# A change to a kernel

A Trainium2 kernel in Tile. Each change is traced through the code before it is run; then its result is given, and at the end why.

## The inputs

From the reference program:

~~~python
kernel_name = 'mk_hybrid_d1_jaxref_r4_6a0e86'
~~~

The reference program's inputs, by name, type and shape:

~~~text
L0_attn_a_x: float32 [4, 1024, 256]
L0_attn_a_w_qkv: float32 [768, 256]
L0_attn_a_w_gated: float32 [256, 256]
L0_attn_a_w_proj: float32 [256, 256]
L0_attn_a_gn_weight: float32 [256]
L0_attn_a_gn_bias: float32 [256]
L0_attn_b_time_maa_x: float32 [256]
L0_attn_b_time_maa_wkvrg: float32 [5, 256]
L0_attn_b_tm_w1: float32 [256, 160]
L0_attn_b_tm_w2: float32 [5, 32, 256]
L0_attn_b_time_decay: float32 [256]
L0_attn_b_td_w1: float32 [256, 64]
L0_attn_b_td_w2: float32 [64, 256]
L0_attn_b_time_faaaa: float32 [16, 16]
L0_attn_b_Wr: float32 [256, 256]
L0_attn_b_Wk: float32 [256, 256]
L0_attn_b_Wv: float32 [256, 256]
L0_attn_b_Wg: float32 [256, 256]
L0_attn_b_Wo: float32 [256, 256]
L0_attn_b_ln_w: float32 [256]
L0_attn_b_ln_b: float32 [256]
L0_ffn_Wg: float32 [8, 256]
L0_ffn_bg: float32 [8]
L0_ffn_w1: float32 [8, 512, 256]
L0_ffn_w2: float32 [8, 256, 256]
~~~

## The kernel

This version passes the check below. Parts that the changes do not touch are left out, as marked.

~~~python
from contextlib import ExitStack
import numpy as np
import concourse.bass as bass
import concourse.tile as tile
from concourse import mybir
from concourse.ap import dram_disjoint_views
from concourse._compat import with_exitstack
F32 = mybir.dt.float32
I32 = mybir.dt.int32
AF = mybir.ActivationFunctionType
ALU = mybir.AluOpType
AX = mybir.AxisListType
P = 128
B, T, C = 4, 1024, 256
KC = C // P
BLK = 512
NB = T // BLK
NT = BLK // P
H, D = 16, 16
GH = P // D
E = 8
DFF = 512
EPS = 1e-5
NEG = -3.0e38
GRP = 4
NBLK = B * NB
HB = NBLK // 2
HT = HB * NT
NSL = 2 * HT + E - 1
O_ID = 0
O_KEY = O_ID + P
O_TRI = O_KEY + E
O_ALL = O_TRI + P
O_STEP = O_ALL + P
O_CHAIN = O_STEP + HT
O_NUM = O_CHAIN + HT * E
N_KEEP = O_NUM + NSL
O_CAUSAL = 0
O_GAMMA = O_CAUSAL + P
O_PAR = O_GAMMA + KC * P
N_RET = O_PAR + 2
N_AVG = P
O_PICK = 0
O_SEL = O_PICK + 4 * P
O_SUM = O_SEL + 4 * 32
N_CORE = O_SUM + P
O_CEN = 0
O_VAR = O_CEN + P
O_REP = O_VAR + KC * 32
N_TAIL = O_REP + KC * P
A_RET = N_KEEP
A_AVG = A_RET + N_RET
A_CORE = A_AVG + N_AVG
A_TAIL = A_CORE + N_CORE
N_CONST = A_TAIL + N_TAIL
V_GNW, V_GNB, V_MAAX, V_MAA, V_DECAY, V_U, V_LNW, V_LNB = 0, 1, 2, 3, 8, 9, 10, 11
N_VEC = 12
# ... lines 58 to 82 left out
):
    nc = tc.nc
    mm = nc.tensor.matmul
    F = bass.MemoryType.PSUM
    def pool(name, side="left"):
        return tc.alloc_tile_pool(name=name, bufs=1, side=side, reuse_waits="tile")
    def banks(name):
        return tc.alloc_tile_pool(name=name, bufs=1, space=F, reuse_waits="tile")
    keep = pool("keep")
    small = tc.alloc_tile_pool(name="small", bufs=4)
    ps = banks("ps")
    def psum(shape, name, tag="mm"):
        t = ps.tile([P, 512], F32, name=name, tag=tag, bufs=3 if tag == "mm" else 1)
        n = int(np.prod(shape[1:]))
        if len(shape) == 2:
            return t[:, :n]
        return t[:, :n].rearrange("p (a b) -> p a b", b=shape[2])
    cst = keep.tile([P, N_KEEP], F32, name="cst")
    nc.sync.dma_start(out=cst, in_=consts[:, 0:N_KEEP])
    res = {}
    def load_x(b):
        for k in range(NB):
            r = keep.tile([P, NT, C], F32, name=f"res{b}_{k}", tag=f"res{b}_{k}")
            nc.sync.dma_start(
                out=r, in_=x[b, k * BLK : (k + 1) * BLK, :].rearrange("(i p) c -> p i c", p=P)
            )
            res[b * NB + k] = r
    load_x(0)
    vec = keep.tile([P, KC, N_VEC], F32, name="vec")
    nc.sync.dma_start(out=vec, in_=vecs.rearrange("p (k n) -> p k n", k=KC))
    ident = cst[:, O_ID : O_ID + P]
    key = cst[:, O_KEY : O_KEY + E].unsqueeze(1).to_broadcast([P, HT, E])
    before = cst[:, O_TRI : O_TRI + P]
    every = cst[:, O_ALL : O_ALL + P]
    steps = cst[:, O_STEP : O_STEP + HT].unsqueeze(1).to_broadcast([P, E, HT])
    chain = cst[:, O_CHAIN : O_CHAIN + HT * E]
    number = cst[:, O_NUM : O_NUM + NSL]
    mhalf = keep.tile([P, NT], F32, name="mhalf")
    nc.gpsimd.memset(mhalf, -0.5)
    def weight(src, name, where):
        n = src.shape[1]
        t = where.tile([P, KC, n], F32, name=name)
        nc.sync.dma_start(out=t, in_=src.rearrange("(k p) n -> p k n", p=P))
        return t
    def inv_sqrt(o, var, n, name, scale=1.0):
        t = small.tile([P, n], F32, name=name, tag=f"var{n}", bufs=2)
        nc.gpsimd.tensor_scalar(t, var, scale, EPS, ALU.mult, ALU.add)
        nc.gpsimd.tensor_tensor(o, t, mhalf[:, :n], ALU.pow)
    def stats_of(r, rstd, shift, who):
        mv = small.tile([P, NT, 2], F32, name=f"{who}mv", tag="mv")
        for i in range(NT):
            st = small.tile([P, 6], F32, name=f"{who}st", tag="st")
            nc.vector.bn_stats(st, r[:, i, :])
            nc.vector.bn_aggr(mv[:, i, :], st)
        inv_sqrt(rstd, mv[:, :, 1], NT, f"{who}ve")
        nc.gpsimd.tensor_scalar(shift, mv[:, :, 0], -1.0, None, ALU.mult)
        nc.gpsimd.tensor_tensor(shift, shift, rstd, ALU.mult)
    def across(xn, n, out, who):
        tp = psum([P, 2 * KC, P], f"{who}xtp").rearrange("p (i k) t -> p i k t", k=KC)
        for i in range(2):
            for k in range(KC):
                nc.tensor.transpose(tp[:, i, k, :], xn(2 * n + i)[:, k * P : (k + 1) * P], ident)
        nc.scalar.copy(out.rearrange("p k (i t) -> p i k t", i=2), tp)
    def project_part(zT, w, r, i, who):
        op = psum([P, 2, C], f"{who}op")
        for n in range(2):
            for c in range(KC):
                mm(op[:, n, :], lhsT=zT[:, c, (i + n) * P : (i + n + 1) * P], rhs=w[:, c, :],
                   start=(c == 0), stop=(c == KC - 1))
        nc.vector.tensor_add(r[:, i : i + 2, :], op, r[:, i : i + 2, :])
    def retention(pt, pa, wide, wqkv, wgate, wproj):
        CH = T // P
        N = B * CH
# ... lines 156 to 159 left out
        slots = []
        for n in range(3):
            t = pa.tile([P, H, 2 * D], F32, name=f"a_vz{n}")
            nc.gpsimd.memset(t, 0.0)
            slots.append(t)
        def normed(bk):
            r = res[bk]
            rstd = small.tile([P, NT], F32, name="a_rstd", tag="rstd")
            shift = small.tile([P, NT], F32, name="a_shift", tag="shift")
            stats_of(r, rstd, shift, "a_")
            xn = pa.tile([P, NT, C], F32, name="a_xn", tag="a_xn", bufs=1)
            for i in range(NT):
                nc.vector.tensor_scalar(
                    xn[:, i, :], r[:, i, :], rstd[:, i : i + 1], shift[:, i : i + 1],
                    ALU.mult, ALU.add,
                )
            xns[bk] = xn
            xT[bk] = pa.tile([P, KC, BLK], F32, name="a_xT", tag="a_xT", bufs=3)
        def turned(bk, n):
            across(lambda i: xns[bk][:, i, :], n, xT[bk][:, :, 2 * n * P : (2 * n + 2) * P], "a_")
        def gate(bk, m):
            if m == 0:
                gT[bk] = pt.tile([P, KC, BLK], F32, name="a_gT", tag="a_gT", bufs=4)
            gp = psum([P, BLK], "a_gp")
            for c in range(KC):
                mm(gp, lhsT=wgate[:, c, m * P : (m + 1) * P], rhs=xT[bk][:, c, :],
                   start=(c == 0), stop=(c == KC - 1))
            nc.scalar.activation(gT[bk][:, m, :], gp, AF.Silu)
        tabs = {}
        def table(i):
            tabs[i] = pa.tile([P, 2, 2 * C], F32, name="tab", tag="tab", bufs=3)
            n = 4 * C
            nc.sync.dma_start(
                out=tabs[i],
                in_=rope[:, (i % CH) * n : (i % CH + 1) * n].rearrange("p (s n) -> p s n", s=2),
            )
        def products(i):
# ... lines 197 to 205 left out
            t1 = qk[i] = pa.tile([P, 2 * C], F32, name="a_t1", tag="a_t1", bufs=3)
            t2 = pa.tile([P, 2 * C], F32, name="a_t2", tag="a_t2", bufs=2)
            nc.vector.tensor_mul(t1, qkp, tabs[i][:, 0, :])
            nc.vector.tensor_mul(t2[:, 0::2], qkp[:, 1::2], tabs[i][:, 1, 0::2])
            nc.vector.tensor_mul(t2[:, 1::2], qkp[:, 0::2], tabs[i][:, 1, 1::2])
            nc.gpsimd.tensor_add(t1, t1, t2)
            vz[i] = slots[i % 3]
            pairs = vz[i].rearrange("p (j e) d -> p j (e d)", e=2)
            for e in range(2):
                nc.scalar.copy(
                    pairs[:, :, 3 * e * D : (3 * e + 1) * D],
                    vp.rearrange("p (j e d) -> p j e d", e=2, d=D)[:, :, e, :],
                )
        def turn(i):
            tp = psum([P, 2 * KC, P], "a_tp")
            for j in range(2 * KC):
                nc.tensor.transpose(tp[:, j, :], qk[i][:, j * P : (j + 1) * P], ident)
            kT[i] = pa.tile([P, KC, P], F32, name="a_kT", tag="a_kT", bufs=2)
            qm[i] = pa.tile([P, KC, 2, P], F32, name="a_qm", tag="a_qm", bufs=2)
            qT[i] = pa.tile([P, KC, P], F32, name="a_qT", tag="a_qT", bufs=2)
            nc.scalar.copy(kT[i], tp[:, KC : 2 * KC, :])
            nc.scalar.activation(qm[i][:, :, 0, :], tp[:, 0:KC, :], AF.Copy, scale=even)
            nc.scalar.activation(qm[i][:, :, 1, :], tp[:, 0:KC, :], AF.Copy, scale=odd)
            nc.scalar.copy(qT[i], tp[:, 0:KC, :])
        def scores(i):
            sp = wide.tile([P, 4, 4, P], F32, name="a_sp", tag="a_sp")
            for g in range(KC):
                for j in range(4):
                    rows = slice(32 * j, 32 * j + 32)
                    mm(sp[:, j, 2 * g : 2 * g + 2, :], lhsT=kT[i][rows, g, :],
                       rhs=qm[i][rows, g, :, :], start=True, stop=True)
            pts[i] = pa.tile([P, 4, 4, P], F32, name="a_pt", tag="a_pt", bufs=1)
            nc.vector.tensor_mul(
                pts[i].rearrange("p j n t -> p (j n) t"), sp.rearrange("p j n t -> p (j n) t"),
                causal.unsqueeze(1).to_broadcast([P, 16, P]),
            )
        def results(i):
            b, ch = divmod(i, CH)
            if ch == 0:
                yT[b] = pt.tile([P, KC, T], F32, name="a_yT", tag="a_yT", bufs=2)
            old = state.get(i - 1) if ch else None
            yp = psum([P, KC, P], "a_yp", "yp")
            for g in range(KC):
                for n in range(3):
                    if n == 0 and old is None:
                        continue
                    for j in range(4):
                        part = slice(32 * j, 32 * j + 32)
                        mm(yp[part, g, :],
                           lhsT=old[:, g, part] if n == 0 else vz[i][:, GH * g + 2 * j + n - 1, :],
                           rhs=qT[i][:, g, :] if n == 0 else pts[i][:, j, 2 * g + n - 1, :],
                           start=(n == (old is None)), stop=(n == 2), skip_group_check=True)
            nc.scalar.copy(yT[b][:, :, ch * P : (ch + 1) * P], yp)
            if ch == CH - 1:
                return
            kv = psum([P, KC, P], "a_kv")
            for g in range(KC):
                v = vz[i][:, GH * g : GH * (g + 1), :].rearrange("p (j e) d -> p j (e d)", e=2)
                for e in range(2):
                    mm(kv[:, g, :].rearrange("p (j e d) -> p j e d", e=2, d=D)[:, :, e, :],
                       lhsT=qk[i][:, C + g * P : C + (g + 1) * P],
                       rhs=v[:, :, 3 * e * D : (3 * e + 1) * D], start=True, stop=True)
            new = pa.tile([P, KC, P], F32, name="a_state", tag="a_state", bufs=2)
            if old is None:
                nc.vector.tensor_mul(new, kv, gamma)
            else:
                ssum = pa.tile([P, KC, P], F32, name="a_ssum", tag="a_ssum", bufs=2)
                nc.vector.tensor_add(ssum, kv, old)
                nc.gpsimd.tensor_mul(new, ssum, gamma)
            state[i] = new
        def spread_in(b):
            st = small.tile([P, KC, NB, 6], F32, name="a_stats", tag="a_stats", bufs=2)
            mv = small.tile([P, KC, 2], F32, name="a_gmv", tag="a_gmv", bufs=2)
            for g in range(KC):
                for k in range(NB):
                    nc.vector.bn_stats(st[:, g, k, :], yT[b][:, g, k * BLK : (k + 1) * BLK])
                nc.vector.bn_aggr(mv[:, g, :], st[:, g, :, :])
            stats[b] = mv
        def mean_of(b):
            mv = stats[b]
            mp = psum([P, KC], "a_mp")
            mm(mp, lhsT=avg, rhs=mv[:, :, 0], start=True, stop=True)
            mean = small.tile([P, KC], F32, name="a_mean", tag="a_mean", bufs=2)
            nc.vector.tensor_copy(mean, mp)
            dev = small.tile([P, KC], F32, name="a_dev", tag="a_dev", bufs=2)
            nc.vector.tensor_sub(dev, mv[:, :, 0], mean)
            nc.vector.tensor_mul(dev, dev, dev)
            spread = small.tile([P, KC], F32, name="a_spread", tag="a_spread", bufs=2)
            nc.vector.tensor_add(spread, dev, mv[:, :, 1])
            norm[b] = (mean, spread)
        def scale_of(b):
            mean, spread = norm[b]
            vp = psum([P, KC], "a_varp")
            mm(vp, lhsT=avg, rhs=spread, start=True, stop=True)
            var = small.tile([P, KC], F32, name="a_var", tag="a_var", bufs=2)
            nc.vector.tensor_copy(var, vp)
            rstd = small.tile([P, KC], F32, name="a_rs", tag="a_rs", bufs=2)
            inv_sqrt(rstd, var, KC, "a_gve")
            scale = small.tile([P, KC], F32, name="a_scale", tag="a_scale", bufs=2)
            nc.vector.tensor_mul(scale, rstd, vec[:, :, V_GNW])
            shift = small.tile([P, KC], F32, name="a_shift", tag="a_shift", bufs=2)
            nc.vector.tensor_mul(shift, mean, scale)
            nc.vector.tensor_sub(shift, vec[:, :, V_GNB], shift)
            for k in range(NB):
                bk = b * NB + k
                for g in range(KC):
                    yn = pt.tile([P, BLK], F32, name="a_yn", tag="a_yn", bufs=2)
                    nc.scalar.activation(
                        yn, yT[b][:, g, k * BLK : (k + 1) * BLK], AF.Identity,
                        scale=scale[:, g : g + 1], bias=shift[:, g : g + 1],
                    )
                    nc.gpsimd.tensor_mul(gT[bk][:, g, :], yn, gT[bk][:, g, :])
        def plan(step, f, *a):
            fill[max(step, 0)].append((f, a))
# ... lines 320 to 333 left out
        def begin():
            table(0)
            table(1)
            normed(0)
            turned(0, 0)
            turned(0, 1)
            normed(1)
            products(0)
            products(1)
            turn(0)
        def rest(i):
            for f, a in fill[i]:
                f(*a)
# ... lines 347 to 361 left out
    class Half:
        def __init__(self, layer, half):
            self.layer, self.half = layer, half
            self.xg, self.yg, self.ev, self.xt, self.act, self.aT = {}, {}, {}, {}, {}, {}
            self.rows = {}
        def sm(self, shape, name, dt=F32, bufs=1):
            return ph.tile(shape, dt, name=name, tag=name, bufs=bufs)
        def block(self, n):
            if n == 0:
                self.logit = self.sm([P, HT, E], "m_logit")
                self.rstd = self.sm([P, HT], "m_rstd", bufs=2)
                self.shift = self.sm([P, HT], "m_shift", bufs=2)
            cols = slice(n * NT, (n + 1) * NT)
            stats_of(res[HB * self.half + n], self.rstd[:, cols], self.shift[:, cols], "m_")
        def normed(self, i, tag, bufs):
            xn = ph.tile([P, C], F32, name=tag, tag=tag, bufs=bufs)
            nc.scalar.activation(
                xn, res[HB * self.half + i // NT][:, i % NT, :], AF.Identity,
                scale=self.rstd[:, i : i + 1], bias=self.shift[:, i : i + 1],
            )
            return xn
        def logits(self, n):
            tT = ph.tile([P, KC, BLK], F32, name="m_tT", tag="m_tT", bufs=1)
# ... lines 385 to 395 left out
            )
        def route(self):
            if not hasattr(self, "pieces"):
                self.pieces = self.routing()
            next(self.pieces, None)
        def routing(self):
            sm, logit = self.sm, self.logit
            def wide(t):
                return t.unsqueeze(2).to_broadcast([P, HT, E])
# ... lines 405 to 438 left out
            mm(rp[:, 0, :], lhsT=before, rhs=both, start=True, stop=True)
            mm(rp[:, 1, :], lhsT=every, rhs=both, start=True, stop=True)
            yield
            cnt = sm([P, E, HT], "m_cnt")
            nc.vector.tensor_copy(cnt, rp[:, 1, :].rearrange("p (i e) -> p e i", e=E))
            run = sm([P, E, HT], "m_run")
            nc.vector.tensor_tensor_scan(
                run.rearrange("p e i -> p (e i)"), chain, cnt.rearrange("p e i -> p (e i)"), 0.0,
                ALU.mult, ALU.add,
            )
            more = sm([P, E, HT], "m_more")
# ... lines 450 to 454 left out
            first = sm([P, E], "m_first")
            nc.vector.tensor_tensor_scan(first, every[:, 0:E], tiles, 0.0, ALU.mult, ALU.add)
            nc.vector.tensor_sub(first, first, tiles)
            yield
            off = sm([P, E, HT], "m_off")
            nc.vector.tensor_sub(off, run, cnt)
            nc.vector.scalar_tensor_tensor(
                off, first.unsqueeze(2).to_broadcast([P, E, HT]), float(P), off, ALU.mult, ALU.add
            )
            slot = sm([P, HT, E], "m_slot")
# ... lines 465 to 469 left out
            for n in range(2):
# ... lines 471 to 473 left out
                nc.vector.tensor_reduce(f, s, AX.X, ALU.add)
                a = sm([P, HT], f"m_at{n}", I32, bufs=2)
                nc.vector.tensor_copy(a, f)
                self.at.append(a)
# ... lines 478 to 484 left out
            nc.vector.tensor_reduce(of, reach, AX.X, ALU.add)
            self.ofi = sm([P, NSL], "m_ofi", I32, bufs=2)
            nc.vector.tensor_copy(self.ofi, of)
        def send(self, i):
            xn = self.normed(i, "m_row", 6)
            for n in range(2):
                nc.gpsimd.indirect_dma_start(
                    out=xg_views[self.half][2 * i + n][:, :],
                    out_offset=bass.IndirectOffsetOnAxis(ap=self.at[n][:, i : i + 1], axis=0),
                    in_=xn, in_offset=None,
                )
        def fetch(self, j):
            if j % GRP == 0:
                n = min(GRP, NSL - j)
                t = px.tile([P, GRP, C], F32, name="m_xg", tag="m_xg", bufs=2)
# ... lines 500 to 505 left out
            tp = px2.tile([P, KC, P], F32, name="m_xtp", tag="m_xtp", bufs=2)
# ... lines 507 to 510 left out
            self.xt[j] = px.tile([P, KC, P], F32, name="m_xt", tag="m_xt", bufs=2)
            nc.scalar.copy(self.xt[j], tp)
        def up(self, j):
            hp = psum([P, DFF], "m_hp")
            for c in range(KC):
                mm(hp, lhsT=self.xt[j][:, c, :],
                   rhs=w1a[:, bass.ds(self.ev[j], 1), c, :].rearrange("p o n -> p (o n)"),
                   start=(c == 0), stop=(c == KC - 1))
            sg = px.tile([P, C], F32, name="m_sg", tag="m_sg", bufs=2)
            nc.scalar.activation(sg, hp[:, 0:C], AF.Silu)
            self.act[j] = px.tile([P, C], F32, name="m_a", tag="m_a", bufs=2)
            nc.vector.tensor_mul(self.act[j], hp[:, C : 2 * C], sg)
        def turn(self, j):
            tp = px2.tile([P, KC, P], F32, name="m_atp", tag="m_atp", bufs=2)
            for c in range(KC):
                nc.tensor.transpose(tp[:, c, :], self.act[j][:, c * P : (c + 1) * P], ident)
            self.aT[j] = px.tile([P, KC, P], F32, name="m_aT", tag="m_aT", bufs=2)
            nc.vector.tensor_copy(self.aT[j], tp)
        def down(self, j):
# ... lines 530 to 534 left out
            if j % GRP == 0:
                self.yg[j // GRP] = px.tile([P, GRP, C], F32, name="m_yg", tag="m_yg", bufs=2)
            t = self.yg[j // GRP]
            nc.scalar.copy(t[:, j % GRP, :], op)
            if j % GRP == GRP - 1 or j == NSL - 1:
                j0, n = j - j % GRP, j % GRP + 1
# ... lines 541 to 545 left out
        def expert(self, j):
            self.ev[j] = nc.tensor.value_load(
                self.ofi[0:1, j : j + 1], min_val=0, max_val=E - 1)
        def tiles(self, extra):
            self.fetch(0)
            self.expert(0)
            for j in range(NSL + 1):
                if j + 1 < NSL:
                    self.fetch(j + 1)
                if j > 0:
                    self.turn(j - 1)
                if j < NSL:
                    self.up(j)
# ... lines 559 to 564 left out
        def ask(self, i):
            for n in range(2):
                y = self.rows[i, n] = ph.tile([P, C], F32, name="m_row", tag="m_row", bufs=6)
                nc.gpsimd.indirect_dma_start(
                    out=y[:, :], out_offset=None, in_=yg_all[self.half][:, :],
                    in_offset=bass.IndirectOffsetOnAxis(ap=self.at[n][:, i : i + 1], axis=0),
                )
        def take(self, i):
            bk = HB * self.half + i // NT
            r = res[bk][:, i % NT, :]
            for n in range(2):
                nc.vector.scalar_tensor_tensor(
                    r, self.rows[i, n], self.share[n][:, i : i + 1], r, ALU.mult, ALU.add
                )
            if self.layer == 1 and i % NT == NT - 1:
# ... lines 580 to 584 left out
    def rwkv(pi, w):
        st = [dict() for _ in range(NBLK)]
        def half(where, name, bufs=2):
            return where.tile([P, BLK], F32, name=name, tag=name, bufs=bufs)
        def full(where, name, bufs=2, n=BLK):
            return where.tile([P, KC, n], F32, name=name, tag=name, bufs=bufs)
        def normed(j):
            d = st[j]
            r = res[j]
            rstd = small.tile([P, NT], F32, name="w_rstd", tag="rstd")
            shift = small.tile([P, NT], F32, name="w_shift", tag="shift")
            stats_of(r, rstd, shift, "w_")
            xn = d["xn"] = pi.tile([P, NT, C], F32, name="w_xn", tag="w_xn", bufs=1)
            for i in range(NT):
                nc.scalar.activation(xn[:, i, :], r[:, i, :], AF.Identity,
                                     scale=rstd[:, i : i + 1], bias=shift[:, i : i + 1])
            xT = d["xT"] = full(pi, "w_xT", n=BLK + 1)
            if j % NB == 0:
                nc.gpsimd.memset(xT[:, :, 0:1], 0.0)
            else:
                nc.gpsimd.tensor_copy(xT[:, :, 0:1], st[j - 1]["xT"][:, :, BLK : BLK + 1])
        def turn(j):
            d = st[j]
            xT = d["xT"]
            for n in range(2):
                across(lambda i: d["xn"][:, i, :], n,
                       xT[:, :, 1 + 2 * n * P : 1 + (2 * n + 2) * P], "w_")
            d["now"] = xT[:, :, 1 : BLK + 1]
            d["sx"] = full(pi, "w_sx", 1)
            nc.gpsimd.tensor_sub(d["sx"], xT[:, :, 0:BLK], d["now"])
        def mix(j, part):
            d = st[j]
            if part == 0:
                dst, lo, n = half(pi, "w_m0", 1), 0, P
            else:
                dst, lo, n = pi.tile([32, BLK], F32, name="w_m1", tag="w_m1", bufs=1), P, 32
            d["m", part] = dst
            mp = psum([P, BLK], "w_mp")
            for c in range(KC):
                mm(mp[:n, :], lhsT=w["tm_now"][:, c, lo : lo + n], rhs=d["now"][:, c, :],
                   start=(c == 0), stop=False)
            for c in range(KC):
                mm(mp[:n, :], lhsT=w["tm_old"][:, c, lo : lo + n], rhs=d["xT"][:, c, 0:BLK],
                   start=False, stop=(c == KC - 1))
            nc.scalar.activation(dst, mp[:n, :], AF.Tanh)
        def deltas(j, parts):
            d = st[j]
            dps = []
            def product(f, c):
                rows = slice(32 * f, 32 * f + 32) if f < 4 else slice(0, 32)
                wt, m = (w["tm_w2a"], d["m", 0]) if f < 4 else (w["tm_w2b"], d["m", 1])
                dp = psum([P, BLK], "w_dp")
                mm(dp, lhsT=wt[rows, c * P : (c + 1) * P], rhs=m[rows, :], start=True, stop=True)
                dps.append((f, c, dp))
            def mixed():
                for f, c, dp in dps:
                    if c == 0:
                        d["xf", f] = full(pi, "w_xf", 4)
                    xf = d["xf", f]
                    nc.vector.scalar_tensor_tensor(
                        xf[:, c, :], dp, vec[:, c, V_MAA + f : V_MAA + f + 1], d["sx"][:, c, :],
                        ALU.add, ALU.mult,
                    )
                    nc.gpsimd.tensor_add(xf[:, c, :], xf[:, c, :], d["now"][:, c, :])
            return [lambda f=f, c=c: product(f, c) for f, c in parts], mixed
        def decay(j):
            d = st[j]
            tp = psum([P, BLK], "w_twp")
            for c in range(KC):
                mm(tp[:64, :], lhsT=w["td_w1"][:, c, :], rhs=d["xf", 0][:, c, :],
                   start=(c == 0), stop=(c == KC - 1))
            d["tw"] = half(pi, "w_tw", 1)
            nc.scalar.activation(d["tw"][:64, :], tp[:64, :], AF.Tanh)
        def decay2(j):
            d = st[j]
            wT = d["wT"] = full(pcs, "w_wT")
            for m in range(KC):
                wp = psum([P, BLK], "w_wp")
                mm(wp, lhsT=w["td_w2"][:, m * P : (m + 1) * P], rhs=d["tw"][:64, :],
                   start=True, stop=True)
                ew = half(pi, "w_ew", 1)
                nc.scalar.activation(ew, wp, AF.Exp, bias=vec[:, m, V_DECAY : V_DECAY + 1])
                nc.scalar.activation(wT[:, m, :], ew, AF.Exp, scale=-1.0)
        def projected(j, n, f):
            d = st[j]
            o = d[n] = full(pct if n == "g" else pcs, f"w_{n}T")
            for m in range(KC):
                pp = psum([P, BLK], "w_pp")
                for c in range(KC):
                    mm(pp, lhsT=w[n][:, c, m * P : (m + 1) * P], rhs=d["xf", f][:, c, :],
                       start=(c == 0), stop=(c == KC - 1))
                if n == "g":
                    nc.scalar.activation(o[:, m, :], pp, AF.Silu)
                else:
                    nc.scalar.copy(o[:, m, :], pp)
            if n == "r":
                d["rk"] = full(pcs, "w_rk", 1)
                nc.gpsimd.tensor_mul(d["rk"], d["k"], o)
        def own(j, g):
            d = st[j]
            cp = psum([P, BLK], "w_cp")
            mm(cp, lhsT=w["sum"][:, g, :], rhs=d["rk"][:, g, :], start=True, stop=True)
            d["bonus", g] = half(pcs, "w_bonus", 1)
            nc.vector.tensor_mul(d["bonus", g], cp, d["v"][:, g, :])
        def fill(j, n, h, among=()):
            d = st[j]
            g, i = divmod(n, 4)
            vb = d["vb", n, h] = pvb.tile([P, 2, BLK], F32, name="w_vb", tag="w_vb", bufs=2)
            for q in range(2):
                rows = slice(32 * (2 * h + q), 32 * (2 * h + q) + 32)
                mm(vb[:, q, :], lhsT=w["pick"][rows, i, :], rhs=d["v"][rows, g, :],
                   start=True, stop=True)
                for f in among[q::2]:
                    f()
        def ready(j, n, h):
            d = st[j]
            s = d["s", n, h] = pcs.tile([P, 2, BLK + 1], F32, name="w_s", tag="w_s", bufs=6)
            if n == 0 and h == 0:
                d["carry"] = pcs.tile([P, 8, 4], F32, name="w_carry", tag="w_carry", bufs=2)
            if j % NB == 0:
                nc.gpsimd.memset(s[:, :, 0:1], 0.0)
            else:
                old = st[j - 1]["carry"][:, n, 2 * h : 2 * h + 2]
                nc.scalar.copy(s[:, :, 0:1], old.unsqueeze(2))
        def run(j, n, h):
            d = st[j]
# ... lines 711 to 713 left out
            for q in range(2):
                nc.vector.tensor_tensor_scan(
                    s[:, q, 1 : BLK + 1], d["wT"][:, g, :], vb[:, q, :],
                    0.0 if j % NB == 0 else st[j - 1]["carry"][:, n, 2 * h + q : 2 * h + q + 1],
                    ALU.mult, ALU.add,
                )
            nc.gpsimd.tensor_mul(
                s[:, :, 0:BLK], s[:, :, 0:BLK],
                d["r"][:, g, :].unsqueeze(1).to_broadcast([P, 2, BLK]),
            )
        def carried(j, n):
            d = st[j]
            if j % NB < NB - 1:
                for h in range(2):
                    nc.scalar.copy(d["carry"][:, n, 2 * h : 2 * h + 2].unsqueeze(2),
                                   d["s", n, h][:, :, BLK : BLK + 1])
        def sums(j, n):
            d = st[j]
            g, i = divmod(n, 4)
            if i == 0:
                d["yp", g] = psum([P, BLK], "w_yp", "yp")
                for q in range(4):
                    part = slice(32 * q, 32 * q + 32)
                    mm(d["yp", g][part, :], lhsT=ident[:, part], rhs=d["bonus", g],
                       start=True, stop=False, skip_group_check=True)
            for q in range(4):
                mm(d["yp", g][32 * q : 32 * q + 32, :], lhsT=w["sel"][:, i, :],
                   rhs=d["s", n, q // 2][:, q % 2, 0:BLK], start=False, stop=(i == 3),
                   skip_group_check=True)
            if i == 3:
                d["y", g] = half(pct, "w_y", 1)
                nc.scalar.copy(d["y", g], d["yp", g])
        def centre(j, g):
            d = st[j]
            if g == 0:
                d["cen"], d["sq"] = full(pct, "w_cen", 1), full(pct, "w_sq", 1)
            yc = psum([P, BLK], "w_yc")
            mm(yc, lhsT=w["centre"], rhs=d["y", g], start=True, stop=True)
            nc.scalar.copy(d["cen"][:, g, :], yc)
            nc.scalar.activation(d["sq"][:, g, :], yc, AF.Square)
        def spread(j):
            d = st[j]
            vp = psum([P, 4, P], "w_varp")
            for i in range(NT):
                for g in range(KC):
                    mm(vp[32 * i : 32 * i + 32, 0, :], lhsT=w["var"][:, g, :],
                       rhs=d["sq"][:, g, i * P : (i + 1) * P], start=(g == 0), stop=(g == KC - 1),
                       skip_group_check=True)
            d["rstd"] = w["rstd"]
            rsqrt(vp, pct, d["rstd"])
        def gated(j, g):
            d = st[j]
            if g == 0:
                d["z"] = full(pct, "w_sq", 1)
            rp = psum([P, BLK], "w_rp")
            mm(rp, lhsT=w["rep"][:, g, :], rhs=d["rstd"], start=True, stop=True)
            t = d["cen"][:, g, :]
            nc.vector.tensor_mul(t, t, rp)
            nc.scalar.activation(t, t, AF.Identity, scale=w["lnw"][:, g, :], bias=w["lnb"][:, g, :])
            nc.gpsimd.tensor_mul(d["z"][:, g, :], t, d["g"][:, g, :])
        def out_part(j, i):
            project_part(st[j]["z"], w["o"], res[j], i, "w_")
        def both(j, parts):
            products, mixed = deltas(j, parts)
            for f in products:
                f()
            mixed()
        first = [
            [(0, normed)],
            [(0, turn)],
            [(0, mix, 0), (0, mix, 1)],
            [(0, both, [(0, 0), (0, 1)])],
            [(0, both, [(1, 0), (1, 1)])],
            [(0, both, [(2, 0), (2, 1)]), (0, decay), (1, normed)],
            [(0, both, [(3, 0), (3, 1)]), (1, turn)],
            [],
            [(0, decay2), (0, projected, "v", 2), (0, projected, "k", 1),
             (0, both, [(4, 0), (4, 1)])],
            [(0, projected, "r", 3)],
        ]
        given = {
            (1, 1): [(0, 0), (1, 0)],
            (2, 1): [(0, 1), (1, 1)],
            (3, 0): [(2, 0), (3, 0)],
            (4, 0): [(2, 1), (3, 1)],
            (5, 1): [(4, 0), (4, 1)],
        }
        amid = {
            0: [(1, mix, 0)],
            1: [(0, projected, "g", 4)],
            2: [(1, mix, 1)],
            3: [(1, decay)],
            4: [(1, decay2)],
            5: [(1, projected, "k", 1), (2, normed)],
            6: [(1, projected, "v", 2)],
            7: [(1, projected, "r", 3)],
        }
        late = {
            0: [(0, own, 0)],
            1: [(-1, centre, 1)],
            2: [(-1, spread)],
            3: [(-1, gated, 0), (-1, gated, 1), (0, own, 1)],
            4: [(-1, out_part, 0)],
            5: [(-1, out_part, 2), (0, centre, 0)],
            6: [(2, turn)],
            7: [],
        }
        def do(parts, j):
            for dj, f, *a in parts:
                if 0 <= j + dj < NBLK:
                    f(j + dj, *a)
        def prepare(n):
            do(first[n], 0)
        def step(j, n):
            def filled(jn, nn, h):
                parts = given.get((n, h)) if j + 1 < NBLK else None
                products, mixed = deltas(j + 1, parts) if parts else ((), None)
                if jn < NBLK:
                    fill(jn, nn, h, products)
                if mixed:
                    mixed()
            following = (j, n + 1) if n < 7 else (j + 1, 0)
            if j == 0 and n == 0:
                for h in range(2):
# ... lines 838 to 843 left out
            filled(*following, 0)
            if following[0] < NBLK:
                for h in range(2):
                    ready(*following, h)
            do(late[n], j)
            if n > 0:
                carried(j, n - 1)
                sums(j, n - 1)
            elif j > 0:
                carried(j - 1, 7)
                sums(j - 1, 7)
        def finish(n):
            if n == 0:
                sums(NBLK - 1, 7)
            else:
                do([p for p in late[n] if p[0] == -1], NBLK)
        return prepare, step, finish
    def rsqrt(v, pool, out):
        nc.vector.tensor_scalar_add(v[:, 1, :], v[:, 0, :], EPS)
        x = pool.tile([P, P], F32, name="q_x", tag="q_x", bufs=2)
        nc.scalar.copy(x, v[:, 1, :])
        nc.vector.tensor_single_scalar(
            v[:, 2, :].bitcast(I32), v[:, 1, :].bitcast(I32), 1, op=ALU.logical_shift_right)
        y = v[:, 3, :]
        nc.vector.tensor_scalar(
            y.bitcast(I32), v[:, 2, :].bitcast(I32), -1, 0x5F3759DF, ALU.mult, ALU.add)
        e = pool.tile([P, P], F32, name="q_e", tag="q_e", bufs=2)
        for last in (False, False, True):
            nc.vector.tensor_mul(e, x, y)
            nc.vector.scalar_tensor_tensor(e, e, -0.5, y, ALU.mult, ALU.mult)
            if not last:
                nc.vector.scalar_tensor_tensor(y, e, 1.5, y, ALU.add, ALU.mult)
        for i in range(4):
            rows = slice(32 * i, 32 * i + 32)
            nc.vector.scalar_tensor_tensor(
                out[rows, i * P : (i + 1) * P], e[rows, :], 1.5, y[rows, :], ALU.add, ALU.mult
            )
    def rwkv_inputs(pi):
        w = {n: weight(s, f"w_{n}", pi) for n, s in
             (("tm_old", tm_w1), ("td_w1", td_w1), ("k", w_k), ("r", w_r))}
        w["tm_now"] = pi.tile([P, KC, 5 * 32], F32, name="w_tm_now")
        nc.vector.tensor_copy(w["tm_now"], w["tm_old"])
        for c in range(KC):
            nc.vector.tensor_scalar_mul(
                w["tm_old"][:, c, :], w["tm_old"][:, c, :], vec[:, c, V_MAAX : V_MAAX + 1])
        nc.vector.tensor_sub(w["tm_now"], w["tm_now"], w["tm_old"])
        w["tm_w2a"] = pi.tile([P, C], F32, name="tm_w2a")
        nc.sync.dma_start(out=w["tm_w2a"], in_=tm_w2[0:P, :])
        w["tm_w2b"] = pi.tile([32, C], F32, name="tm_w2b")
        nc.sync.dma_start(out=w["tm_w2b"], in_=tm_w2[P : P + 32, :])
        w["td_w2"] = pi.tile([64, C], F32, name="td_w2")
        nc.sync.dma_start(out=w["td_w2"], in_=td_w2)
        for n, src in (("v", w_v), ("g", w_g)):
            t = pi.tile([P, KC, C], F32, name=f"w_{n}")
            flat = pi.tile([P, KC, C], F32, name=f"w_{n}0", tag="w_xf", bufs=4)
            nc.sync.dma_start(out=flat, in_=src.rearrange("(k p) n -> p k n", p=P))
            for c in range(KC):
                for g in range(KC):
                    nc.gpsimd.tensor_copy(
                        t[:, c, g * P : (g + 1) * P].rearrange("p (q i h) -> p q i h", q=4, i=4),
                        flat[:, c, g * P : (g + 1) * P].rearrange(
# ... lines 905 to 908 left out
    def rwkv_rest(w):
        core = pcs.tile([P, N_CORE], F32, name="core_c")
        nc.sync.dma_start(out=core, in_=consts[:, A_CORE:A_TAIL])
        after = pct.tile([P, N_TAIL], F32, name="tail_c")
        nc.sync.dma_start(out=after, in_=consts[:, A_TAIL:N_CONST])
        def cols(t, o, n, k=None):
            t = t[:, o : o + n * (k or 1)]
            return t if k is None else t.rearrange("p (k n) -> p k n", k=k)
        w["pick"], w["sel"] = cols(core, O_PICK, P, 4), cols(core, O_SEL, 32, 4)
        w["sum"], w["centre"] = cols(core, O_SUM, P), cols(after, O_CEN, P)
        w["var"], w["rep"] = cols(after, O_VAR, 32, KC), cols(after, O_REP, P, KC)
        w["o"] = pct.tile([P, KC, C], F32, name="w_o")
        ln = pct.tile([P, KC, N_VEC], F32, name="w_ln")
# ... lines 922 to 933 left out
        w["rstd"] = pct.tile([P, BLK], F32, name="w_rstd")
        nc.gpsimd.memset(w["rstd"], 0.0)
        total = w["sum"]
        w["sum"] = pcs.tile([P, KC, P], F32, name="w_sum")
        for g in range(KC):
            nc.vector.tensor_scalar_mul(w["sum"][:, g, :], total, vec[:, g, V_U : V_U + 1])
    xg_all = [tc.dram_tile([NSL * P, C], F32, name=f"xg_all{h}") for h in range(2)]
    yg_all = [tc.dram_tile([NSL * P, C], F32, name=f"yg_all{h}") for h in range(2)]
    xg_views = [dram_disjoint_views(t, 2 * HT) for t in xg_all]
    wr = weight(router, "wr", keep)
    bias = keep.tile([P, E], F32, name="bias")
    nc.sync.dma_start(out=bias, in_=router_b.partition_broadcast(P))
    ph = pool("ph")
    def load_w1(where):
        w1a = where.tile([P, E, KC, DFF], F32, name="w1a")
        for e in range(E):
            nc.sync.dma_start(out=w1a[:, e, :, :], in_=w1[e].rearrange("(k p) n -> p k n", p=P))
        return w1a
    def load_w2(where):
        w2a = where.tile([P, E, KC, C], F32, name="w2a")
        for e in range(E):
            nc.sync.dma_start(out=w2a[:, e, :, :], in_=w2[e].rearrange("(k p) n -> p k n", p=P))
        return w2a
    ctx.enter_context(
        tc.manual_schedule(engines={mybir.EngineType.PE, mybir.EngineType.Activation}))
    moes = [[Half(n, h) for h in range(2)] for n in range(2)]
    pw1 = pool("pw1", "right")
    prt, prm = pool("prt"), pool("prm")
    wide = banks("wide")
    ret_c = prm.tile([P, N_RET], F32, name="ret_c")
# ... lines 964 to 966 left out
    avg = prt.tile([P, P], F32, name="avg")
# ... lines 968 to 973 left out
    zero = prm.tile([P, C], F32, name="zero")
    nc.gpsimd.memset(zero, 0.0)
    begin, step, rest = retention(prt, prm, wide, wqkv, wgate, wproj)
    begin()
    for b in range(1, B):
        load_x(b)
    CHUNKS = B * T // P
    PIECES = 6
    m = moes[0][0]
    for i in range(CHUNKS):
# ... lines 984 to 994 left out
        if i in (15, 17, 22, 24):
            m.block((15, 17, 22, 24).index(i))
        if i in (16, 18, 23, 25):
            m.logits((16, 18, 23, 25).index(i))
        if i == 26:
            for _ in range(PIECES):
                m.route()
        if i >= 27:
            for t in range(3 * (i - 27), min(3 * (i - 26), HT)):
                m.send(t)
        if i in (28, 30):
            moes[0][1].block((i - 28) // 2)
        if i in (29, 31):
            moes[0][1].logits((i - 29) // 2)
    m.send(HT - 1)
    prm.release()
    wide.release()
    des = tc.manual_schedule(engines={mybir.EngineType.DVE, mybir.EngineType.Pool})
    des.__enter__()
    pw1b = pool("pw1b", "right")
    w2a = load_w2(pw1b)
    px = pool("px", "right")
    px2 = banks("px2")
    extra = {}
    def add(j, f, *a):
        extra.setdefault(j, []).append((f, *a))
# ... lines 1021 to 1023 left out
    for n, j in ((2, 5), (3, 7)):
        add(j, m.block, n)
        add(j + 2, m.logits, n)
    for n in range(PIECES):
        add(10 + n, m.route)
    for i in range(HT):
        add(10 + PIECES + i, m.send, i)
    moes[0][0].tiles(extra)
    prt.release()
    pi = pool("pi")
    w = rwkv_inputs(pi)
    prepare, wstep, finish = rwkv(pi, w)
    extra = {}
    m = moes[0][0]
    for i in range(HT):
        add(2 + i, m.ask, i)
        add(4 + i, m.take, i)
    for n in range(8):
        add(10 + 3 * n, prepare, n)
    moes[0][1].tiles(extra)
    px2.release()
    px.release()
    pw1b.release()
    pw1.release()
    pct, pcs, pvb = pool("pct", "right"), pool("pcs", "right"), banks("pvb")
    rwkv_rest(w)
    for n in range(8, 10):
        prepare(n)
    back, next_a, next_b = moes[0][1], moes[1][0], moes[1][1]
    extra = {}
    for i in range(HT):
        add(i, back.ask, i)
        add(i + 2, back.take, i)
        add(46 + i, next_a.send, i)
    for n in range(2 * HB - 1):
        m = (next_a, next_b)[n // HB]
        add(8 * n + 14, m.block, n % HB)
        add(8 * n + 15, m.logits, n % HB)
    for n in range(PIECES):
        add(40 + n, next_a.route)
    for j in range(NBLK):
        for n in range(8):
            wstep(j, n)
            for f, *a in extra.get(8 * j + n, ()):
                f(*a)
            if j == NBLK - 1 and n == 1:
                pi.release()
                pw2 = pool("pw2")
                w1a, w2a = load_w1(pw2), load_w2(pw2)
    finish(0)
    pvb.release()
    pcs.release()
    px = pool("px", "right")
    px2 = banks("px2")
    extra = {}
    m = next_b
    for n in range(1, 6):
        add(n, finish, n)
    add(6, m.block, HB - 1)
    add(8, m.logits, HB - 1)
    for n in range(PIECES):
        add(9 + n, m.route)
    for i in range(HT):
        add(9 + PIECES + i, m.send, i)
    next_a.tiles(extra)
    extra = {}
    for i in range(HT):
        add(2 + i, next_a.ask, i)
        add(4 + i, next_a.take, i)
    next_b.tiles(extra)
    for i in range(HT):
        next_b.ask(i)
        next_b.take(i)
    des.__exit__(None, None, None)
    for p in (px2, px, pct, pw2, ph, ps, small, keep):
        p.release()
def rope_tables():
# ... lines 1101 to 1105 left out
    sv = ((half + f(0.4 * D)) / f(1.4 * D)).astype(f)
    scale = np.repeat(sv[None, :] ** ((t - T // 2) / f(512.0))[:, None], 2, axis=-1)
    freq, scale = freq.astype(np.float64), scale.astype(np.float64)
    gamma = (f(1.0) - f(2.0) ** (f(-5.0) - np.arange(H, dtype=f))).astype(np.float64)
    pos = np.arange(T) % P
    up = gamma[None, :] ** pos[:, None]
    sign = np.where(np.arange(D) % 2 == 0, -1.0, 1.0)
    out = np.empty((T, 2, 2, H, D), np.float64)
    for j, (s, g) in enumerate(((scale * D**-0.5, up), (1.0 / scale, 1.0 / up))):
        out[:, 0, j] = (np.cos(freq) * s)[:, None, :] * g[:, :, None]
        out[:, 1, j] = (np.sin(freq) * s * sign)[:, None, :] * g[:, :, None]
    out = out.reshape(T // P, P, 2 * 2 * C).transpose(1, 0, 2)
    return np.ascontiguousarray(out.reshape(P, -1).astype(f))
def constants():
    c = np.zeros((P, N_CONST), np.float32)
    i = np.arange(P)
    block = i[:, None] // D == i[None, :] // D
    c[:, O_ID : O_ID + P] = np.eye(P)
    c[:, O_KEY : O_KEY + E] = np.arange(E, 0, -1)
# ... lines 1125 to 1131 left out
    for g in range(KC):
        gamma = 1.0 - 2.0 ** (-5.0 - (GH * g + i // D))
        m[:, O_GAMMA + g * P : O_GAMMA + (g + 1) * P] = block * (gamma**P)[:, None]
    m[:, O_PAR] = (i // D) % 2 == 0
    m[:, O_PAR + 1] = (i // D) % 2 == 1
    c[:, A_AVG : A_AVG + P] = block / D
    m = c[:, A_CORE:]
    head, part = i % GH, i // GH % 4
# ... lines 1140 to 1147 left out
    same = head[:, None] == head[None, :]
# ... lines 1149 to 1154 left out
def kernel(**inputs):
# ... lines 1156 to 1183 left out
    }
    nc = bacc.Bacc("TRN2", target_bir_lowering=False, num_devices=1)
    arrays, args = {}, {}
    for name, v in given.items():
        v = np.ascontiguousarray(v)
        arrays[f"in_{name}"] = v
        args[name] = nc.dram_tensor(
            f"in_{name}", v.shape, mybir.dt.from_np(v.dtype), kind="ExternalInput"
        ).ap()
    args["out"] = nc.dram_tensor("out_0", (B, T, C), F32, kind="ExternalOutput").ap()
# ... lines 1194 to 1198 left out
~~~

## The check

Each version is built for the chip and then run in the instruction-level simulator with its race detector on. The run must end, and the outputs must be finite and agree with the reference within bounds. A version can fail by a data race, a semaphore race, a deadlock, NaN or inf, wrong values, a read of memory that it has not written, or a refusal by the build. The simulator fills memory that was never written with NaN and refuses most reads of bytes that still belong to an earlier tile. Tile gives a tile its slot at its first write; tiles of one tag take their slots in the order in which the code first writes them, while other ready work may be reordered; a deadlock over slots is found when the kernel is built. The race detector takes semaphore waits and drains, with what follows from them, as order. Queue order serves between TensorE's matmuls and transposes, except in the row-tile case below; on another engine it does not order a compute instruction's write after an earlier compute instruction's read, whatever the distance. It also counts as data races, when nothing orders them, two engines on one PSUM bank and 32-partition quadrant, reads included; two matmuls from different row tiles of one tiling mode into one bank and quadrant; and two Pool instructions in which different Q7 cores both read or both write the same 16 partitions, the cores being counted from each operand's start partition. A wait on an engine's compute instruction covers its earlier compute instructions. Most reads of SBUF or PSUM bytes last written under another tensor's name are refused, padding included.

## Change 1, to the kernel above

~~~diff
--- before.py
+++ after.py
@@ -119,6 +119,8 @@
     number = cst[:, O_NUM : O_NUM + NSL]
     mhalf = keep.tile([P, NT], F32, name="mhalf")
     nc.gpsimd.memset(mhalf, -0.5)
+    eps = keep.tile([P, 1], F32, name="eps")
+    nc.gpsimd.memset(eps, EPS)
     def weight(src, name, where):
         n = src.shape[1]
         t = where.tile([P, KC, n], F32, name=name)
@@ -640,12 +642,14 @@
                 for f, c, dp in dps:
                     if c == 0:
                         d["xf", f] = full(pi, "w_xf", 4)
-                    xf = d["xf", f]
-                    nc.vector.scalar_tensor_tensor(
-                        xf[:, c, :], dp, vec[:, c, V_MAA + f : V_MAA + f + 1], d["sx"][:, c, :],
-                        ALU.add, ALU.mult,
-                    )
-                    nc.gpsimd.tensor_add(xf[:, c, :], xf[:, c, :], d["now"][:, c, :])
+                    xf = d["xf", f][:, c, :]
+                    maa, sx = vec[:, c, V_MAA + f : V_MAA + f + 1], d["sx"][:, c, :]
+                    if f in (0, 2):
+                        nc.vector.scalar_tensor_tensor(xf, dp, maa, sx, ALU.add, ALU.mult)
+                    else:
+                        nc.scalar.activation(xf, dp, AF.Identity, bias=maa)
+                        nc.gpsimd.tensor_mul(xf, xf, sx)
+                    nc.gpsimd.tensor_add(xf, xf, d["now"][:, c, :])
             return [lambda f=f, c=c: product(f, c) for f, c in parts], mixed
         def decay(j):
             d = st[j]
@@ -785,18 +789,18 @@
             [(0, both, [(0, 0), (0, 1)])],
             [(0, both, [(1, 0), (1, 1)])],
             [(0, both, [(2, 0), (2, 1)]), (0, decay), (1, normed)],
-            [(0, both, [(3, 0), (3, 1)]), (1, turn)],
+            [(0, both, [(3, 0), (3, 1)])],
             [],
             [(0, decay2), (0, projected, "v", 2), (0, projected, "k", 1),
              (0, both, [(4, 0), (4, 1)])],
-            [(0, projected, "r", 3)],
+            [(0, projected, "r", 3), (1, turn)],
         ]
         given = {
             (1, 1): [(0, 0), (1, 0)],
             (2, 1): [(0, 1), (1, 1)],
             (3, 0): [(2, 0), (3, 0)],
             (4, 0): [(2, 1), (3, 1)],
-            (5, 1): [(4, 0), (4, 1)],
+            (6, 1): [(4, 0), (4, 1)],
         }
         amid = {
             0: [(1, mix, 0)],
@@ -812,10 +816,10 @@
             0: [(0, own, 0)],
             1: [(-1, centre, 1)],
             2: [(-1, spread)],
-            3: [(-1, gated, 0), (-1, gated, 1), (0, own, 1)],
-            4: [(-1, out_part, 0)],
-            5: [(-1, out_part, 2), (0, centre, 0)],
-            6: [(2, turn)],
+            3: [(-1, gated, 0), (0, own, 1)],
+            4: [(-1, gated, 1)],
+            5: [(-1, out_part, 0)],
+            6: [(-1, out_part, 2), (0, centre, 0), (2, turn)],
             7: [],
         }
         def do(parts, j):
@@ -859,20 +863,12 @@
                 do([p for p in late[n] if p[0] == -1], NBLK)
         return prepare, step, finish
     def rsqrt(v, pool, out):
-        nc.vector.tensor_scalar_add(v[:, 1, :], v[:, 0, :], EPS)
-        x = pool.tile([P, P], F32, name="q_x", tag="q_x", bufs=2)
-        nc.scalar.copy(x, v[:, 1, :])
-        nc.vector.tensor_single_scalar(
-            v[:, 2, :].bitcast(I32), v[:, 1, :].bitcast(I32), 1, op=ALU.logical_shift_right)
-        y = v[:, 3, :]
-        nc.vector.tensor_scalar(
-            y.bitcast(I32), v[:, 2, :].bitcast(I32), -1, 0x5F3759DF, ALU.mult, ALU.add)
+        y = pool.tile([P, P], F32, name="q_y", tag="q_y", bufs=2)
+        nc.scalar.activation(y, v[:, 0, :], AF.Ln, bias=eps)
+        nc.scalar.activation(y, y, AF.Exp, scale=-0.5)
         e = pool.tile([P, P], F32, name="q_e", tag="q_e", bufs=2)
-        for last in (False, False, True):
-            nc.vector.tensor_mul(e, x, y)
-            nc.vector.scalar_tensor_tensor(e, e, -0.5, y, ALU.mult, ALU.mult)
-            if not last:
-                nc.vector.scalar_tensor_tensor(y, e, 1.5, y, ALU.add, ALU.mult)
+        nc.vector.scalar_tensor_tensor(e, v[:, 0, :], EPS, y, ALU.add, ALU.mult)
+        nc.vector.scalar_tensor_tensor(e, e, -0.5, y, ALU.mult, ALU.mult)
         for i in range(4):
             rows = slice(32 * i, 32 * i + 32)
             nc.vector.scalar_tensor_tensor(
@@ -1054,13 +1050,13 @@
     for i in range(HT):
         add(i, back.ask, i)
         add(i + 2, back.take, i)
-        add(46 + i, next_a.send, i)
+        add(48 + i, next_a.send, i)
     for n in range(2 * HB - 1):
         m = (next_a, next_b)[n // HB]
-        add(8 * n + 14, m.block, n % HB)
-        add(8 * n + 15, m.logits, n % HB)
+        add(8 * n + 15, m.block, n % HB)
+        add(8 * n + 16, m.logits, n % HB)
     for n in range(PIECES):
-        add(40 + n, next_a.route)
+        add(42 + n, next_a.route)
     for j in range(NBLK):
         for n in range(8):
             wstep(j, n)
@@ -1077,8 +1073,9 @@
     px2 = banks("px2")
     extra = {}
     m = next_b
-    for n in range(1, 6):
-        add(n, finish, n)
+    add(0, m.logits, HB - 2)
+    for j, n in ((1, 1), (2, 2), (3, 3), (4, 4), (5, 5), (5, 6)):
+        add(j, finish, n)
     add(6, m.block, HB - 1)
     add(8, m.logits, HB - 1)
     for n in range(PIECES):
~~~

### Trace

1. The diff in order.
 - `eps`: new [P, 1] F32 tile in `keep`, filled by a Pool memset.
 - `deltas.mixed`: f in (0, 2) keeps the DVE form; f = 1, 3, 4 goes to a ScalarE `activation` out of PSUM `dp` into `xf`, then a Pool multiply by `sx`.
 - `first`: `(1, turn)` moves from entry 6 to entry 9. `given`: f = 4 moves from (5, 1) to (6, 1).
 - `late`: `gated 1` to 4, `out_part 0` to 5, `out_part 2` and `centre 0` to 6, before `(2, turn)`.
 - `rsqrt`: Ln and Exp into the new tag `q_y` and one Newton step; `q_x` goes.
 - Main loop: sends at 48+i, block at 8n+15, logits at 8n+16, route at 42+n.
 - Tail: `m.logits, HB - 2` at 0, and the `finish` list gains n = 6.

2. `eps`. The writer is `nc.gpsimd.memset(eps, EPS)`, and the only reader is `bias=eps` in `rsqrt`. The shape [P, 1] is a per-partition bias, which the Trainium skill allows for ACTIVATE as a [128,1] pointer. The memset is emitted long before any `spread`, and Tile waits on it. Growth is one small padded tile; `q_y` takes the bytes of `q_x` (two of [P, P] F32). No total can be formed.

3. `mixed`, values. Old: (dp + maa) * sx, then + now. New: Identity with bias `maa` gives dp + maa, Pool multiplies by `sx`, Pool adds `now`. Same algebra. ScalarE reads PSUM; Pool touches only `xf`, `sx` and `now`, all in SBUF, so its lack of PSUM access is not met. Every Pool operand starts at partition 0, so each core keeps its own 16 partitions, and Tile orders the in-place chain.

4. Does the Pool read of `sx` deadlock with `w_sx`, which has one buffer? The queue order of Pool is fixed by `manual_schedule(engines={DVE, Pool})`. `turn(1)` issues the Pool `tensor_sub` into `d["sx"]` of block 1, which needs all reads of block 0's `sx` finished. The last is f = 4 in entry 8, `(0, both, [(4, 0), (4, 1)])`, now a Pool multiply. With `turn(1)` left in entry 6, Pool would wait on its own later instruction. Entry 9 now holds `(0, projected, "r", 3), (1, turn)`, after entry 8. That line closes the prologue.

5. The same question in the loop. Block j+1's f = 4 deltas are now in step 6, h = 1, and `turn(j+2)` is in `late[6]`. Part of `step` is left out. The printed end has `filled(*following, 0)`, then `ready`, then `do(late[n], j)`, and no h = 1 call follows, so any h = 1 call lies in the omitted lines ahead of it. For j = 0: Pool multiplies by sx(1) for f = 4, then `do(late[6], 0)` writes sx(2). For j = 5, sx(6) is read and then sx(7) written; for j = 6, `turn(8)` is skipped by the range test. Order holds.

6. `w_xn` has one buffer. normed(1) writes it at entry 5 and turn(1) reads it at entry 9; no other normed lies between, and normed(2) comes at j = 0, `amid[5]`. mix(1, 0) in `amid[0]` needs `d["now"]`, set in entry 9. `w_xT` has two: normed(2) takes xT(0)'s slot, whose last reader is the Pool add for f = 4 in entry 8. Satisfied.

7. `w_xf`, four buffers, first writes in order f0, f1, f2, f3, f4. In the loop f4 at (6, 1) needs f0's slot, read last by decay in `amid[3]`. The next f0 at (1, 1) needs f1's slot (k, `amid[5]`), f1 needs f2's (v, `amid[6]`), f2 at (3, 0) needs f3's (r, `amid[7]`), f3 needs f4's (g, `amid[1]` of the next block). Each reader precedes. f4 is read by `projected "g"` one block later, after (6, 1). `m` part 1 is written at `amid[2]` and next rewritten a block later.

8. PSUM in `mixed`. Two `dp` tiles out of three "mm" banks are alive, then one reader each; nothing else allocates "mm" between the products and `mixed()`. ScalarE waits for PE on that bank, PE for an earlier reader. No cycle.

9. `late`. z(j-1) is first written in `gated 0` at 3, under tag `w_sq` with one buffer; sq(j-1) was read by `spread` at 2. `gated 1` fills the second half at 4, and out_part reads both halves at 5 and 6. `(0, centre, 0)` then claims `w_sq` and `w_cen` after `out_part 2` in the same list; cen(j-1) was last read at 4. y(j, 0) is written by sums(j, 3) in step 4, read at 6, and y(j, 1) reuses that slot in step 0 of j+1. g(j-1) lives in two buffers, and g(j+1) appears later, at the next block's `amid[1]`. All in order.

10. `rsqrt`, legality. `vp` column block 0 is written over all four quadrants by i = 0..3, so `v[:, 0, :]` has no unwritten byte. ScalarE reads it for Ln, writes SBUF `y`, and Exp rewrites `y`. DVE's `scalar_tensor_tensor(e, v[:, 0, :], EPS, y, ...)` has a single PSUM input and needs `y`, so it follows Exp and with it the Ln read: no two-engine overlap on the bank. In the row loop, `e[rows, :]` and `y[rows, :]` begin in the same quadrant, so the two-SBUF-input hang condition is absent.

11. `rsqrt`, values. y = exp(-0.5 ln(v + eps)). Squares are non-negative; the weights of `w["var"]` are in lines left out, but the quantity is named and used as a variance, so the Ln argument is at least about 1e-5. e = -0.5 (v + eps) y², and the result is (e + 1.5) y: a Newton step. The Trainium skill puts measured exp error at up to 165 ULP, near 2e-5; a Newton step squares a relative error of that size. Finite and accurate.

12. Main-loop indices. out_part(n, 2) runs at 8(n+1)+6 = 8n+14; block at 8n+15 follows it. n = 0: 14, 15, 16. n = 3: logits at 40, route 42..47, sends 48..63. n = 4: block at 47, logits at 48; `m_logit` has one buffer, but its slot goes with the first write, in logits rather than in `block`, after route ended at 47. n = 6: block at 63, logits at 64, beyond the loop's last index 63. Is it lost? The tail adds `add(0, m.logits, HB - 2)` with m = next_b; 6 % 4 = 2 = HB - 2. Not lost, provided the partly left out `tiles` serves index 0, which its loop from j = 0 suggests.

13. Tail. finish 1..4 give centre 1, spread, gated 0, gated 1; index 5 runs finish 5 and 6, the two out_parts, before `block(HB - 1)` at 6, which reads res[7]. `finish` filters on -1, so `centre` and `turn` in `late[6]` drop out. Their tiles lie in `pct`, released last. For j = 7, `pi` is released after n = 1, and no moved call touches `pi` later, since `given` needs j + 1 < NBLK.

14. Weighing. No fault was found. The riskiest new access is the Pool read of single-buffered `sx` against the next block's subtraction; `[(0, projected, "r", 3), (1, turn)]` closes it in the prologue and `(6, 1)` ahead of `late[6]` in the loop. The remaining doubt is the omitted parts of `step` and `tiles`. The forecast is that the version passes.

Verdict before the run: it passes the check (chance of passing: 84 in 100).

### Result

The version passed the check.

## Why change 1 passed

A near version deadlocked:

~~~text
DeadlockException: Deadlock detected!
Tile w_sx_6363 (needed by I-6364, InstTensorTensor from kernel.py::616) is waiting for a slot of tag 'w_sx' (without tag= or offset=, a tile's tag is its name) of pool 'pi' (bufs=1); all of that tag's slots are held by w_sx_5754.
If the tiles on a line above must be live at the same time, raise bufs= for their tag or give some of them another tag.
  line 1190, in kernel: with tile.TileContext(nc) as tc:
~~~

From that version to this one:

~~~diff
--- before.py
+++ after.py
@@ -790,9 +790,9 @@
             [(0, both, [(1, 0), (1, 1)])],
             [(0, both, [(2, 0), (2, 1)]), (0, decay), (1, normed)],
-            [(0, both, [(3, 0), (3, 1)]), (1, turn)],
+            [(0, both, [(3, 0), (3, 1)])],
             [],
             [(0, decay2), (0, projected, "v", 2), (0, projected, "k", 1),
              (0, both, [(4, 0), (4, 1)])],
-            [(0, projected, "r", 3)],
+            [(0, projected, "r", 3), (1, turn)],
         ]
         given = {
@@ -801,5 +801,5 @@
             (3, 0): [(2, 0), (3, 0)],
             (4, 0): [(2, 1), (3, 1)],
-            (7, 1): [(4, 0), (4, 1)],
+            (6, 1): [(4, 0), (4, 1)],
         }
         amid = {
@@ -817,9 +817,9 @@
             1: [(-1, centre, 1)],
             2: [(-1, spread)],
-            3: [(0, own, 1)],
-            4: [(-1, gated, 0)],
-            5: [(-1, gated, 1), (0, centre, 0)],
-            6: [(-1, out_part, 0), (2, turn)],
-            7: [(-1, out_part, 2)],
+            3: [(-1, gated, 0), (0, own, 1)],
+            4: [(-1, gated, 1)],
+            5: [(-1, out_part, 0)],
+            6: [(-1, out_part, 2), (0, centre, 0), (2, turn)],
+            7: [],
         }
         def do(parts, j):
@@ -1054,6 +1054,6 @@
     for n in range(2 * HB - 1):
         m = (next_a, next_b)[n // HB]
-        add(8 * n + 16, m.block, n % HB)
-        add(8 * n + 17, m.logits, n % HB)
+        add(8 * n + 15, m.block, n % HB)
+        add(8 * n + 16, m.logits, n % HB)
     for n in range(PIECES):
         add(42 + n, next_a.route)
@@ -1074,5 +1074,6 @@
     extra = {}
     m = next_b
-    for j, n in ((1, 1), (2, 2), (3, 4), (4, 5), (5, 6), (5, 7)):
+    add(0, m.logits, HB - 2)
+    for j, n in ((1, 1), (2, 2), (3, 3), (4, 4), (5, 5), (5, 6)):
         add(j, finish, n)
     add(6, m.block, HB - 1)
~~~

The place that could most easily have broken is `w_sx`, a tag with one buffer in `pi`. The change turns the f = 1, 3, 4 reads of `sx` from DVE into `nc.gpsimd.tensor_mul(xf, xf, sx)`, while `nc.gpsimd.tensor_sub(d["sx"], ...)` in `turn` writes the next block's tile. `manual_schedule` fixes the Pool order, so every Pool read of the old tile must be issued before that subtraction.

This version keeps that order: `[(0, projected, "r", 3), (1, turn)]` comes after `(0, both, [(4, 0), (4, 1)])` in the prologue, and `(6, 1): [(4, 0), (4, 1)]` comes before `(2, turn)` in `late[6]`.

The near version had `(1, turn)` two entries before block 0's f = 4 and, in the loop, f = 4 at `(7, 1)`, after `late[6]`. Either makes Pool wait on its own later instruction. The message shows the rule: `w_sx_6363` waits for the one slot held by `w_sx_5754`. It does not name the blocks; the prologue pair is likely, being issued first.

The earlier passing kernel also had `(1, turn)` before f = 4. There the reader of `sx` was the DVE `scalar_tensor_tensor`, so Pool waited on another engine, and its loop had f = 4 at `(5, 1)`.

The trace in hindsight. The forecast was right, and by the right cause: step 4 predicted the near version's prologue deadlock, and step 5 covered the loop order.

Step 13 is false in "Their tiles lie in `pct`, released last": `pct` is third of eight in the final release tuple, after `px2` and `px`; it is still released after every `finish` call.

Step 5 inferred the place of the h = 1 call from left-out lines of `step`, step 12 assumed that `tiles` serves index 0, and step 11 took the weights of `w["var"]` from their name. The pass settles that this build has no slot cycle and that the outputs agree with the reference in the simulator; it settles nothing about a chip.

To carry over. When a reader of a single-buffered tile moves to the engine that also writes the next tile of that tag, and that engine's order is fixed, check in both prologue and loop that the last read is issued before the next write.
